# A change to a kernel

A Trainium2 kernel in raw Bass. Each change is traced through the code before it is run; then its result is given, and at the end why.

## The inputs

From the reference program:

~~~python
kernel_name = 'mk_vit_tower_d4_tok_img512_r4_fbfe20'
~~~

The reference program's inputs, by name, type and shape:

~~~text
x: float32 [64, 3, 96, 96]
L0_tok_w: float32 [128, 768]
L0_tok_b: float32 [128]
L0_attn_w_qkv: float32 [384, 128]
L0_attn_w_proj: float32 [128, 128]
L0_attn_b_proj: float32 [128]
L0_attn_ln_gamma: float32 [128]
L0_attn_ln_beta: float32 [128]
L0_ffn_rw: float32 [7, 128]
L0_ffn_rb: float32 [7]
L0_ffn_w1: float32 [8, 128, 512]
L0_ffn_b1: float32 [8, 512]
L0_ffn_w2: float32 [8, 512, 128]
L0_ffn_b2: float32 [8, 128]
L1_attn_W_in: float32 [128, 772]
L1_attn_conv_w: float32 [512, 4]
L1_attn_conv_b: float32 [512]
L1_attn_dt_bias: float32 [4]
L1_attn_A_log: float32 [4]
L1_attn_D_skip: float32 [4]
L1_attn_gnorm_w: float32 [256]
L1_attn_W_out: float32 [256, 128]
L1_attn_n1_g: float32 [128]
L1_attn_n1_b: float32 [128]
L1_attn_ffn_w1: float32 [128, 512]
L1_attn_ffn_b1: float32 [512]
L1_attn_ffn_w2: float32 [512, 128]
L1_attn_ffn_b2: float32 [128]
L1_attn_n3_g: float32 [128]
L1_attn_n3_b: float32 [128]
L1_ffn_Wr: float32 [128, 8]
L1_ffn_br: float32 [8]
L1_ffn_W1: float32 [8, 128, 512]
L1_ffn_b1: float32 [8, 512]
L1_ffn_W2: float32 [8, 512, 128]
L1_ffn_b2: float32 [8, 128]
L2_attn_WQ: float32 [8, 128, 64]
L2_attn_WV: float32 [8, 128, 64]
L2_attn_WU: float32 [512, 128]
L2_ffn_Wg: float32 [128, 8]
L2_ffn_W1: float32 [8, 128, 256]
L2_ffn_b1: float32 [8, 256]
L2_ffn_W2: float32 [8, 256, 128]
L2_ffn_b2: float32 [8, 128]
L3_attn_wq: float32 [8, 64, 16]
L3_attn_wk: float32 [8, 64, 16]
L3_attn_wv: float32 [8, 64, 16]
L3_attn_wo: float32 [128, 512]
L3_attn_gamma: float32 [128]
L3_attn_beta: float32 [128]
L3_ffn_r_w1: float32 [128, 32]
L3_ffn_r_b1: float32 [32]
L3_ffn_r_w2: float32 [32, 3]
L3_ffn_r_b2: float32 [3]
L3_ffn_wq0: float32 [128, 128]
L3_ffn_wk0: float32 [128, 128]
L3_ffn_wv0: float32 [128, 128]
L3_ffn_wo0: float32 [128, 128]
L3_ffn_wq1: float32 [128, 128]
L3_ffn_wk1: float32 [128, 64]
L3_ffn_wv1: float32 [128, 64]
L3_ffn_wo1: float32 [128, 128]
L3_ffn_wq2: float32 [128, 128]
L3_ffn_wk2: float32 [128, 16]
L3_ffn_wv2: float32 [128, 16]
L3_ffn_wo2: float32 [128, 128]
~~~

## The kernel

This version passes the check below. Parts that the changes do not touch are left out, as marked.

~~~python
from contextlib import ExitStack, contextmanager
import numpy as np
import concourse.bass as bass
from concourse import mybir
F32 = mybir.dt.float32
BF16 = mybir.dt.bfloat16
F32R = mybir.dt.float32r
ALU = mybir.AluOpType
ACT = mybir.ActivationFunctionType
AX = mybir.AxisListType.X
BATCH = 64
S = 36
D = 128
# ... lines 14 to 16 left out
P = TB * S
G = -(-BATCH // TB)
NH = 8
HD = 16
SLOT = 32
QUAD = 4
CHUNKS = [(c, min(QUAD, G - c)) for c in range(0, G, QUAD)]
NT = BATCH * S // 128
# ... lines 25 to 27 left out
def steps(eng, step, depth, count=G):
# ... lines 29 to 36 left out
def live(t, k, count=G):
    return not isinstance(t, int) or 0 <= t - k < count
def at_least(eng, sem, value):
    if not isinstance(value, int) or value > 0:
        eng.wait_ge(sem, value)
class Shared:
    pass
def keep_busy(pe, m, psum, n):
    for _ in range(n):
        pe.matmul(psum[:, 0:256], m.ident, m.const[:, 0:256], start=True, stop=True, skip_group_check=True)
class Weights:
    def __init__(self, wv, scale, wqk=None, wo=None, own=None, factors=None):
        self.wqk, self.wv, self.wo, self.scale, self.own, self.factors = wqk, wv, wo, scale, own, factors
        self.fold = factors is not None
@contextmanager
def semaphores(nc, prefix, again=None):
    made = []
    with ExitStack() as ctx:
        def sem(name):
            made.append((again or ctx).enter_context(nc.semaphore(f"{prefix}_{name}")))
            return made[-1]
        yield sem
        if again is None:
            with nc.Block() as block:
                @block.gpsimd
                def _(pool):
                    for s in made:
                        pool.sem_clear(s)
def patch_phase(nc, m, io):
    with ExitStack() as ctx:
        sem = ctx.enter_context(semaphores(nc, "tok"))
        loaded = [sem(f"loaded{c}") for c in range(len(CHUNKS))]
# ... lines 69 to 78 left out
        block = ctx.enter_context(nc.Block())
        @block.sync
        def _(sp):
            sp.dma_start(m.const[:, :], io["const"]).then_inc(w_loaded, 16)
            sp.dma_start(tokw[:, :], io["tokw"]).then_inc(w_loaded, 16)
            for n, (c, k) in enumerate(CHUNKS[0::2]):
                sp.dma_start(pats[:, :, c * P:(c + k) * P], io["patches"][:, :, c * P:(c + k) * P]).then_inc(loaded[2 * n], 16)
# ... lines 86 to 96 left out
            def turn(n):
                c, k = CHUNKS[n]
                pe.wait_ge(biased, n + 1)
                at_least(pe, h_ready, n - 1)
                for g in range(k):
                    mm = pe.transpose(m.bank[2 + n % 2][0:P, g * D:(g + 1) * D],
                                      hT[:, n % 2, g * P:(g + 1) * P], m.ident[:, :])
                mm.then_inc(turned, 1)
# ... lines 105 to 125 left out
        def _(dve):
            for n, (c, k) in enumerate(CHUNKS):
                dve.wait_ge(turned, n + 1)
                dve.tensor_copy(m.H[:, c * D:(c + k) * D], m.bank[2 + n % 2][0:P, 0:k * D]).then_inc(h_ready, 1)
            dve.wait_ge(h_ready, len(CHUNKS))
# ... lines 131 to 139 left out
    depth = 7 if post_norm else 6
    marked = spare and not post_norm
    with ExitStack() as ctx:
        sem = ctx.enter_context(semaphores(nc, name))
        sb = lambda s, shape, dt=F32: ctx.enter_context(nc.sbuf_tensor(f"{name}_{s}", shape, dt))
        w_loaded = sem("w_loaded")
        stat_chain = sem("stat_chain")
        var_eps = sem("var_eps")
        rstd_ready = sem("rstd_ready")
        xn_ready = sem("xn_ready")
        xt_psum = sem("xt_psum")
        xt_ready = sem("xt_ready")
# ... lines 152 to 165 left out
        y_psum = sem("y_psum")
# ... lines 167 to 172 left out
        bn6 = sb("bn6", [P, 2, 6])
        mv = sb("mv", [P, 2, 2])
        ve = sb("ve", [P, 2, 1])
        rstd = sb("rstd", [P, 2, 1])
# ... lines 177 to 181 left out
        shift = sb("shift", [P, 2, NH])
# ... lines 183 to 207 left out
            h_done = sem("h_done")
# ... lines 209 to 218 left out
        block = ctx.enter_context(nc.Block())
        @block.sync
        def _(sp):
            if not w.fold:
                sp.dma_start(wqk[:, :, :], w.wqk).then_inc(w_loaded, 16)
                sp.dma_start(wo[:, :, :], w.wo).then_inc(w_loaded, 16)
            else:
                sp.dma_start(wqk[:, 0, 0:256], w.own).then_inc(w_loaded, 16)
                sp.dma_start(f_in[:, :], w.factors).then_inc(w_loaded, 16)
            if w.wv is not None:
                sp.dma_start(wv[:, :, :], w.wv).then_inc(w_loaded, 16)
            if early is not None:
                early(sp)
# ... lines 232 to 521 left out
def group_statistics(dve, src, bn6, mv, done):
    for c, k in CHUNKS:
        for g in range(c, c + k):
            dve.bn_stats(bn6[:, g, :], src[:, g * D:(g + 1) * D])
        dve.drain()
        for g in range(c, c + k):
            ins = dve.bn_aggr(mv[:, g, :], bn6[:, g, :])
        ins.then_inc(done, 1)
def inverse_deviations(pool, m, mv, rstd, stats_ready, var_eps, rstd_ready):
    for n, (c, k) in enumerate(CHUNKS):
        pool.wait_ge(stats_ready, n + 1)
        r = rstd[:, c:c + k]
        pool.tensor_tensor(r, mv[:, c:c + k, 1:2].rearrange("p g c -> p (g c)"), m.eps[0:P, :].broadcast_to([P, k]), ALU.add).then_inc(var_eps, 1)
        pool.wait_ge(var_eps, n + 1)
        pool.tensor_tensor(r, r, m.mhalf[0:P, :].broadcast_to([P, k]), ALU.pow).then_inc(rstd_ready, 1)
def prepare_phase(nc, m, name, router=None, bias=None, means=False, tiled=False, rows=None, raw_rows=None):
    width, count = (128, NT) if tiled else (P, G)
    with ExitStack() as ctx:
        sem = ctx.enter_context(semaphores(nc, name, m.kept))
# ... lines 541 to 547 stand in the diff
        xt_ready = sem("xt_ready")
        lg_psum = sem("lg_psum")
        done = sem("done")
# ... lines 551 to 557 stand in the diff
        def _(sp):
            if router is not None:
                sp.dma_start(wr[:, :], router).then_inc(w_loaded, 16)
            if raw_rows is not None:
                for c, k in CHUNKS:
                    sp.dma_start(raw_rows[c * P:(c + k) * P, :].rearrange("(g p) d -> p g d", p=P),
                                 m.H[:, c * D:(c + k) * D].rearrange("p (g d) -> p g d", d=D)).then_inc(rows_stored, 16)
            if rows is not None:
                for n, (c, k) in enumerate(CHUNKS):
                    sp.wait_ge(xn_ready, n + 1)
                    sp.dma_start(rows[c * P:(c + k) * P, :].rearrange("(g p) d -> p g d", p=P),
# ... lines 569 to 575 stand in the diff
                pe.wait_ge(w_loaded, 16)
            def route(n):
                c, k = CHUNKS[n]
                pe.wait_ge(xt_ready, n + 1)
# ... lines 580 to 586 stand in the diff
                    mm = pe.transpose(m.bank[n % 2][:, g * P:(g + 1) * P], m.XN[:, (c + g) * D:(c + g + 1) * D], m.ident[0:P, 0:P])
                mm.then_inc(xt_psum, 1)
                if router is not None and n:
                    route(n - 1)
            if router is not None:
# ... lines 592 to 610 stand in the diff
                    dve.tensor_reduce(m.MEANS[:, c * TB:(c + k) * TB], m.XT[:, c * P:(c + k) * P].rearrange("p (b s) -> p b s", s=S),
                                      AX, ALU.add).then_inc(done, 1)
                dve.wait_ge(done, len(CHUNKS))
            if router is not None:
                dve.wait_ge(lg_psum, 1)
                dve.tensor_tensor(m.LG[0:width, 0:count * 8].rearrange("p (g e) -> p g e", e=8),
                                  m.bank[2][0:width, 0:count * 8].rearrange("p (g e) -> p g e", e=8),
                                  bias.unsqueeze(1).broadcast_to([width, count, 8]), ALU.add).then_inc(done, 1)
                dve.wait_ge(done, 1)
# ... lines 620 to 634 left out
def tree_gates(m, sem, sb):
    own, sig = sem("gate_chain"), sem("gate_sigmoid")
# ... lines 637 to 641 left out
    def last(dve):
# ... lines 643 to 646 left out
        for i in range(2):
            up = (left, right)[i][:, :, 0:1]
# ... lines 649 to 653 left out
def best_gates(m, sem, sb, best):
    own, own2, exped, shifted = sem("gate_start"), sem("gate_chain"), sem("gate_exped"), sem("gate_shifted")
    top, tot = sb("top", [128, NT]), sb("tot", [128, NT])
    pr, one, two, tmp = (sb(s, [128, NT, 8]) for s in ("pr", "one", "two", "tmp"))
    shape = [128, NT, 8]
    gate = m.GATE[:, :].rearrange("p (g e) -> p g e", e=8)
    wide = lambda x: x[:, :].unsqueeze(2).broadcast_to(shape)
# ... lines 661 to 686 left out
PARTS = [(0, 0), (0, 1), (1, 0)]
def experts_phase(nc, m, name, w1, w2, b1, func, experts, chunks, b2=None, dst=None, gates=None):
    W, count, blocks = (P, G, CHUNKS) if b2 is None else (128, NT, BLOCKS)
    nb = len(blocks)
    before = 0 if b2 is None else 1
    every = before + experts * nb
    with ExitStack() as ctx:
        sem = ctx.enter_context(semaphores(nc, name))
        sb = lambda s, shape, dt=F32: ctx.enter_context(nc.sbuf_tensor(f"{name}_{s}", shape, dt))
        w1_loaded = [sem("w1_loaded0"), sem("w1_loaded1")]
        loaded = [sem("loaded0"), sem("loaded1")]
        b_loaded = sem("b_loaded")
        hid_psum = sem("hid_psum")
        hid_ready = sem("hid_ready")
        w_high = sem("w_high")
        w_split = sem("w_split")
        x_split = sem("x_split")
        y_psum = sem("y_psum")
        y_used = sem("y_used")
        w1s = sb("w1s", [128, 2, chunks * 128])
        w2s = sb("w2s", [128, 2, chunks * 128])
        b1s = sb("b1s", [128, 2, chunks])
        w1p = sb("w1p", [128, 2, 2, chunks * 128], F32R)
        xp = sb("xp", [128, 2, count * W], F32R)
        hid = sb("hid", [128, 2, chunks, QUAD * W])
# ... lines 712 to 719 left out
            h_done = sem("h_done")
# ... lines 721 to 724 left out
        block = ctx.enter_context(nc.Block())
# ... lines 726 to 759 left out
                def up(n):
                    c0, k = blocks[n]
                    for c in range(chunks):
                        i = n * chunks + c
                        if i >= 4:
                            pe.wait_ge(hid_ready, e * (nb * chunks) + (i - 3))
                        for a, b in PARTS:
                            mm = pe.matmul(m.quad_bank[:, i % 4, 0:k * W], w1p[:, u, a, c * 128:(c + 1) * 128],
                                           xp[:, b, c0 * W:(c0 + k) * W], start=((a, b) == PARTS[0]), stop=((a, b) == PARTS[-1]))
                        mm.then_inc(hid_psum, 1)
                def down(n):
                    c0, k = blocks[n]
                    pe.wait_ge(hid_ready, e * (nb * chunks) + (n + 1) * chunks)
                    if n == 0:
                        at_least(pe, y_used, e * nb + before)
                    elif n > 1:
                        pe.wait_ge(y_used, e * nb + (n - 1 + before))
                    for g in range(k):
                        for c in range(chunks):
                            mm = pe.matmul(m.bank[n % 2][0:W, g * D:(g + 1) * D], hid[:, n % 2, c, g * W:(g + 1) * W],
                                           w2s[:, u, c * 128:(c + 1) * 128], start=(c == 0), stop=(c == chunks - 1))
                    mm.then_inc(y_psum, 1)
# ... lines 782 to 894 left out
ES = 8
ROUTE = {}
for _name, _width in (("before", P), ("ones", 8 * G), ("full", NT), ("tile", 43), ("slot", 128), ("high", 2 * G), ("low", 2 * G), ("real", 1)):
# ... lines 898 to 900 left out
def sorted_experts_phase(nc, m, name, io, func, chunks, best, stored, x_rows, y_rows):
    hid_n = chunks * 128
# ... lines 903 to 906 left out
    with ExitStack() as ctx:
        sem = ctx.enter_context(semaphores(nc, name))
        sb = lambda s, shape, dt=F32: ctx.enter_context(nc.sbuf_tensor(f"{name}_{s}", shape, dt))
# ... lines 910 to 913 left out
        kept = lambda n: m.kept.enter_context(nc.semaphore(f"{name}_{n}"))
        gathered = [kept(f"gathered{b}") for b in range(XB)]
        scattered = [kept(f"scattered{b}") for b in range(YB)]
        xt_psum, xt_ready = sem("xt_psum"), sem("xt_ready")
        staged, hid_psum, hid_ready = sem("staged"), sem("hid_psum"), sem("hid_ready")
        y_psum, y_done = sem("y_psum"), sem("y_done")
        loaded = [sem(f"loaded{n}") for n in range(len(CHUNKS))]
        h_done = sem("h_done")
        rt = sb("rt", [128, ROUTE_WIDTH])
        const = lambda n, p=P: rt[0:p, ROUTE[n][0]:ROUTE[n][0] + ROUTE[n][1]]
# ... lines 924 to 930 left out
        one = [sb(f"one{k}", [P, ES, G]) for k in range(best)]
        both = sb("both", [P, ES, G]) if best == 2 else one[0]
# ... lines 933 to 945 left out
        src = sb("src", [128, tiles], mybir.dt.uint32)
        dst = sb("dst", [128, tiles], mybir.dt.uint32)
# ... lines 948 to 951 left out
        hid = sb("hid", [128, 2, hid_n])
        ys = sb("ys", [128, YB, D])
        y = sb("y", [P, best, G * D])
        block = ctx.enter_context(nc.Block())
        em = lambda x: x[:, :, :].rearrange("p e g -> p g e")
        shape = [P, G, ES]
        wide = lambda x: x.unsqueeze(2).broadcast_to(shape)
# ... lines 959 to 1010 left out
            def turn(j):
                pe.wait_ge(gathered[j % XB], 16 * (j // XB + 1))
                at_least(pe, xt_ready, j - 1)
                pe.transpose(m.bank[2 + j % 2][:, 0:128], xs[:, j % XB, :], m.ident[:, :]).then_inc(xt_psum, 1)
            def up(j):
                pe.wait_ge(xt_ready, j + 1)
                pe.wait_ge(staged, j + 1)
                for h in range(halves):
                    at_least(pe, hid_ready, j * halves + h - 3)
                    for c in range(2):
                        n = (2 * h + c) * 128
                        mm = pe.matmul(m.quad_bank[:, (j * halves + h) % 4, c * 128:(c + 1) * 128], w1t[:, j % 3, n:n + 128],
                                       xT[:, j % 2, :], start=True, stop=True)
                    mm.then_inc(hid_psum, 1)
            def down(j):
                pe.wait_ge(hid_ready, (j + 1) * halves)
                at_least(pe, y_done, j - 1)
                for c in range(chunks):
                    mm = pe.matmul(m.bank[j % 2][:, 0:D], hid[:, j % 2, c * 128:(c + 1) * 128], w2t[:, j % 3, c * 128:(c + 1) * 128],
                                   start=(c == 0), stop=(c == chunks - 1))
                mm.then_inc(y_psum, 1)
# ... lines 1032 to 1054 left out
        def _(dve):
# ... lines 1056 to 1158 left out
            for n, (c, k) in enumerate(CHUNKS):
                dve.wait_ge(loaded[n], 16 * best * (1 + (c + k == G)))
                for i in range(best):
                    if i:
                        dve.wait_ge(h_done, n * best + i)
                    for g in range(c, c + k):
                        rows = last if g == G - 1 else P
                        h = m.H[0:rows, g * D:(g + 1) * D]
                        ins = dve.scalar_tensor_tensor(out=h, in0=y[0:rows, i, g * D:(g + 1) * D], scalar=gate[0:rows, i, g:g + 1],
# ... lines 1168 to 1174 left out
def time_steps(nc, m):
    with ExitStack() as ctx:
        sb = lambda s, shape: ctx.enter_context(nc.sbuf_tensor(f"dt_{s}", shape, F32))
        sem = ctx.enter_context(semaphores(nc, "dt", m.kept))
        own = sem("chain")
# ... lines 1180 to 1183 left out
        block = ctx.enter_context(nc.Block())
        @block.scalar
        def _(act):
            act.activation(a[:, :], m.small("A_log"), ACT.Exp).then_inc(exped, 1)
            act.wait_ge(absolute, 1)
            act.activation(u[:, :], r[:, :], ACT.Exp, scale=-1.0).then_inc(exped, 1)
# ... lines 1190 to 1206 left out
def state_space_phase(nc, m, io):
    with ExitStack() as ctx:
        sem = ctx.enter_context(semaphores(nc, "ss"))
        sb = lambda s, shape, dt=F32: ctx.enter_context(nc.sbuf_tensor(f"ss_{s}", shape, dt))
# ... lines 1211 to 1228 left out
        y_psum = sem("y_psum")
# ... lines 1230 to 1239 left out
        stats = sem("stats")
        eps_added = sem("eps_added")
        rstd_ready = sem("rstd_ready")
        normed = sem("normed")
# ... lines 1244 to 1249 stand in the diff
        half = sb("half", [128, 20])
        wtap = sb("wtap", [128, TAPS, 512])
# ... lines 1252 to 1272 left out
        bn6 = sb("bn6", [P, 2, 6])
        mv = sb("mv", [P, 2, 2])
        ve = sb("ve", [P, 2, 1])
# ... lines 1276 to 1282 stand in the diff
            for dst, src in ((win, io["ss_win"]), (ch, io["ss_ch"]), (drow, io["ss_drow"])):
                sp.dma_start(dst[:, :], src).then_inc(w_loaded, 16)
            sp.dma_start(wout[:, :, :], io["ss_wout"]).then_inc(w_loaded, 16)
            sp.dma_start(wtap[:, :, :], io["ss_taps"]).then_inc(w_loaded, 16)
        @block.gpsimd
        def _(pool):
            def step(t, par):
                q = 1 - par
                if live(t, 1):
                    g = t - 1
                    at_least(pool, z_psum, g - 1)
                    pool.tensor_copy(xTs[:, q, :], m.XT[:, bass.ts(g, P)]).then_inc(xts_ready, 1)
                if live(t, 5):
                    g = t - 5
                    pool.wait_ge(normed, g + 1)
                    at_least(pool, t_psum, g - 1)
                    pool.tensor_tensor(tt[:, q, :], yt[:, q, :], m.row("n1_g"), ALU.mult).then_inc(scaled, 1)
                    pool.wait_ge(scaled, g * 3 + 1)
                    pool.tensor_tensor(tt[:, q, :], tt[:, q, :], m.row("n1_b"), ALU.add).then_inc(scaled, 1)
                    pool.wait_ge(scaled, g * 3 + 2)
                    pool.tensor_tensor(m.T[:, bass.ts(g, D)], tt[:, q, :], m.row("ffn_b2"), ALU.add).then_inc(scaled, 1)
# ... lines 1304 to 1328 left out
        def _(pe):
            pe.wait_ge(w_loaded, 80)
            pe.wait_ge(prepared, 4)
            def step(t, par):
# ... lines 1333 to 1354 left out
                if live(t, 3):
# ... lines 1356 to 1362 left out
                    mm.then_inc(y_psum, 1)
# ... lines 1364 to 1377 left out
                        mm = pe.matmul(o_bank[0:P, 0:D], yT[:, c * P:(c + 1) * P], wout[:, c, :], start=(c == 0), stop=(c == 1))
                    mm.then_inc(o_psum, 1)
# ... lines 1380 to 1386 stand in the diff
        def _(act):
            act.wait_ge(prepared, 4)
            def step(t, par):
                q = 1 - par
                if live(t, 2):
# ... lines 1392 to 1399 left out
                    act.activation(xc[:, par, :], m.bank[3][0:P, 0:CW + P], ACT.Copy).then_inc(xc_ready, 1)
                    act.wait_ge(z_psum, g + 1)
                    at_least(act, yz_ready, g - 1)
                    act.activation(zs[:, par, :], m.bank[1][0:P, 0:CW], ACT.Tanh, scale=0.5).then_inc(z_tanh, 1)
                if live(t, 4):
# ... lines 1405 to 1407 left out
                    act.activation(yT[:, :], m.bank[0][:, 0:2 * P], ACT.Copy).then_inc(yt_ready, 1)
                if live(t, 0):
# ... lines 1410 to 1412 left out
                    for c in range(4):
                        x = m.bank[2][:, c * P:(c + 1) * P]
                        act.activation(cv[:, par, c, :], x, ACT.Identity, scale=0.5, bias=half[:, 16 + c:17 + c])
                        th_c = act.activation(th[:, par, c, :], x, ACT.Tanh, scale=0.5, bias=half[:, 16 + c:17 + c])
# ... lines 1417 to 1421 left out
                    at_least(act, ssq_ready, g)
                    act.activation(sq[:, :], yz[:, q, :], ACT.Square, accum_out=ssq[:, q, :]).then_inc(ssq_ready, 1)
# ... lines 1424 to 1430 stand in the diff
            dve.memset(xp[:, :, :, 0:TAPS - 1].rearrange("p a b k -> p (a b) k"), 0.0).then_inc(prepared, 1)
            dve.wait_ge(w_loaded, 80)
            dve.tensor_tensor(wtap[:, :, :], wtap[:, :, :], win[:, CW:CW + 512].unsqueeze(1).broadcast_to([128, TAPS, 512]),
# ... lines 1434 to 1437 left out
            dve.drain().then_inc(prepared, 1)
            dve.wait_ge(prepared, 4)
            def step(t, par):
                q = 1 - par
                if live(t, 0):
                    g = t
                    at_least(dve, xbc_psum, g - 1)
                    dve.tensor_scalar(xp[:, par, :, TAPS - 1:PADDED], m.XT[:, bass.ts(g, P)].rearrange("p (b s) -> p b s", s=S),
                                      1.0, None, ALU.mult).then_inc(padded, 1)
                if live(t, 1):
                    g = t - 1
                    dve.wait_ge(cv_ready, g + 1)
                    at_least(dve, xc_psum, g - 1)
                    dve.scalar_tensor_tensor(out=sx[:, q, :, :].rearrange("p c j -> p (c j)"), in0=th[:, q, :, :].rearrange("p c j -> p (c j)"),
                                             scalar=1.0, in1=cv[:, q, :, :].rearrange("p c j -> p (c j)"), op0=ALU.add, op1=ALU.mult).then_inc(silu, 1)
# ... lines 1453 to 1458 stand in the diff
                    at_least(dve, mix_ready, g)
                    dve.tensor_tensor(cbm[:, :], xc[:, par, CW:CW + P], m.upto, ALU.mult).then_inc(masked, 1)
                    at_least(dve, y_psum, g - 1)
                    dve.tensor_tensor(xdt[:, par, :].rearrange("p (n c) -> p n c", n=NS), xc[:, par, 0:CW].rearrange("p (n c) -> p n c", n=NS),
                                      m.DT[:, bass.ds(g * 8, NS)].unsqueeze(2).broadcast_to([P, NS, 64]), ALU.mult).then_inc(xdt_ready, 1)
                    dve.wait_ge(decay, g + 1)
                    dve.wait_ge(masked, g + 1)
                    dve.tensor_tensor(M[:, par, :, :], L[:, :, :], cbm[:, :].unsqueeze(1).broadcast_to([P, NS, P]), ALU.mult).then_inc(mix_ready, 1)
# ... lines 1467 to 1469 left out
                if live(t, 5):
                    g = t - 5
                    dve.wait_ge(rstd_ready, g + 1)
                    dve.tensor_scalar(yt[:, q, :], yt[:, q, :], mv[:, q, 0:1], rstd[:, q, :], ALU.subtract, ALU.mult).then_inc(normed, 1)
                if live(t, 3):
                    g = t - 3
                    dve.wait_ge(y_psum, g + 1)
# ... lines 1477 to 1484 left out
                if live(t, 4):
# ... lines 1486 to 1488 left out
                    at_least(dve, normed, g - 1)
                    at_least(dve, scaled, (g - 2) * 3 + 1) if not isinstance(t, int) or g > 1 else None
                    dve.scalar_tensor_tensor(out=yt[:, par, :], in0=o_bank[0:P, 0:D], scalar=rms[:, par, :],
                                             in1=m.XN[:, bass.ts(g, D)], op0=ALU.mult, op1=ALU.add).then_inc(sum_ready, 1)
                    dve.wait_ge(sum_ready, g + 1)
                    at_least(dve, eps_added, g - 1)
                    dve.bn_stats(bn6[:, par, :], yt[:, par, :]).then_inc(stats, 1)
# ... lines 1496 to 1542 stand in the diff
    while real % parts:
        parts += 1
    part = real // parts
    with ExitStack() as ctx:
        sem = ctx.enter_context(semaphores(nc, "bn", m.kept))
        sb = lambda s, shape: ctx.enter_context(nc.sbuf_tensor(f"bn_{s}", shape, F32))
        own = sem("own")
        stats_ready = sem("stats_ready")
        pool_own = sem("pool_own")
        rstd_ready = sem("rstd_ready")
# ... lines 1553 to 1556 left out
        bn6, mv, ve, rstd = sb("bn6", [128, parts, 6]), sb("mv", [128, 2]), sb("ve", [128, 1]), sb("rstd", [128, 1])
        scale, shift = sb("scale", [128, 1]), sb("shift", [128, 1])
        block = ctx.enter_context(nc.Block())
        @block.gpsimd
        def _(pool):
            pool.wait_ge(stats_ready, 1)
            pool.tensor_tensor(ve[:, :], mv[:, 1:2], m.eps, ALU.add).then_inc(pool_own, 1)
            pool.wait_ge(pool_own, 1)
            pool.tensor_tensor(rstd[:, :], ve[:, :], m.mhalf, ALU.pow).then_inc(rstd_ready, 1)
        @block.tensor
        def _(pe):
            for n, (c, k) in enumerate(CHUNKS):
                pe.wait_ge(relued, n + 1)
                at_least(pe, h_ready, n - 1)
                for g in range(k):
                    mm = pe.transpose(m.bank[n % 2][0:P, g * D:(g + 1) * D], m.YT[:, (c + g) * P:(c + g + 1) * P], m.ident[:, :])
                mm.then_inc(turned, 1)
        @block.scalar
        def _(act):
            act.wait_ge(affine_ready, 1)
            for n, (c, k) in enumerate(CHUNKS):
                y = m.YT[:, c * P:(c + k) * P]
                act.activation(y, y, ACT.Relu, scale=scale[:, :], bias=shift[:, :]).then_inc(relued, 1)
# ... lines 1580 to 1595 left out
SETS = 3
# ... lines 1597 to 1602 left out
def routes_phase(nc, m):
    B = G * TB
    with ExitStack() as ctx:
        sem = ctx.enter_context(semaphores(nc, "rt", m.kept))
        sb = lambda s, shape: ctx.enter_context(nc.sbuf_tensor(f"rt_{s}", shape, F32))
        psum = sem("psum")
        hid_ready = sem("hid_ready")
        shifted = sem("shifted")
        exped = sem("exped")
        own = sem("own")
        chosen = sem("chosen")
        placed = sem("placed")
        const = lambda n, p=B: m.rw[0:p, RW[n][0]:sum(RW[n])]
        hid = sb("hid", [128, B])
        lg, pr, one, tmp = (sb(n, [B, 1, SETS]) for n in ("lg", "pr", "one", "tmp"))
# ... lines 1618 to 1624 left out
        block = ctx.enter_context(nc.Block())
        wide = lambda x: x[:, :].unsqueeze(2).broadcast_to([B, 1, SETS])
# ... lines 1627 to 1643 left out
        def _(act):
            act.wait_ge(m.rw_loaded, 16)
            act.wait_ge(psum, 1)
            act.activation(hid[:, :], m.bank[0][:, 0:B], ACT.Relu, scale=1.0 / S, bias=const("b1", 128)).then_inc(hid_ready, 1)
            act.wait_ge(shifted, 1)
            act.activation(pr[:, 0, :], lg[:, 0, :], ACT.Exp).then_inc(exped, 1)
# ... lines 1650 to 1685 left out
def routed_attention_phase(nc, m, name, io, rows, stored, out):
    scale = HD ** -0.5
# ... lines 1688 to 1690 left out
    depth = 4
    with ExitStack() as ctx:
        sem = ctx.enter_context(semaphores(nc, name))
        sb = lambda s, shape, dt=F32: ctx.enter_context(nc.sbuf_tensor(f"{name}_{s}", shape, dt))
        kept = lambda n: m.kept.enter_context(nc.semaphore(f"{name}_{n}"))
# ... lines 1696 to 1701 left out
        xt_psum, xt_ready = sem("xt_psum"), sem("xt_ready")
# ... lines 1703 to 1708 left out
        y_psum, y_done = sem("y_psum"), sem("y_done")
# ... lines 1710 to 1719 left out
        shift = sb("shift", [P, 2, NH])
# ... lines 1721 to 1733 left out
        block = ctx.enter_context(nc.Block())
        @block.sync
        def _(sp):
            def load(j, dst, src, loaded, used_up, cols):
                if 0 <= j < NG:
                    e = sp.value_load(m.SET_OF[0:1, j:j + 1], min_val=0, max_val=SETS - 1)
                    if j > 1:
                        sp.wait_ge(used_up, j - 1)
                    sp.dma_start(dst[:, j % 2, :], src[bass.ds(e, 1)].rearrange("e p n -> p (e n)")).then_inc(loaded[j % 2], 16)
            for j in range(NG + 3):
                load(j, wqk, io[name + "_wqk"], wqk_loaded, qk_psum, 512)
                load(j - 1, wv, io[name + "_wv"], wv_loaded, v_psum, 128)
                load(j - 3, wo, io[name + "_wo"], wo_loaded, y_psum, 256)
# ... lines 1747 to 1860 left out
        def _(act):
# ... lines 1862 to 1867 left out
            def exponentials(g, u, half):
# ... lines 1869 to 1871 left out
                for n in range(4 * half, 4 * half + 4):
                    e = act.activation(E[:, u, n, :], scores[:, n // tiles, n % tiles, :], ACT.Exp, scale=scale,
                                       bias=shift[:, u, n:n + 1], accum_out=total[:, u, n:n + 1])
# ... lines 1875 to 1949 left out
def build(nc, io, out):
    with ExitStack() as ctx:
        m = Shared()
        m.kept = ctx
        m.bank = [ctx.enter_context(nc.psum_tensor(f"bank{b}", [128, 512], F32)) for b in range(4)]
        m.quad_bank = ctx.enter_context(nc.psum_tensor("quad_bank", [128, 4, 512], F32))
        m.H = ctx.enter_context(nc.sbuf_tensor("H", [P, G * D], F32))
        m.const = ctx.enter_context(nc.sbuf_tensor("const", list(io["const"].shape), F32))
        m.cols = ctx.enter_context(nc.sbuf_tensor("cols", list(io["cols"].shape), F32))
        m.rows = ctx.enter_context(nc.sbuf_tensor("rows", list(io["rows"].shape), F32))
        m.bconst = ctx.enter_context(nc.sbuf_tensor("bconst", list(io["bconst"].shape), BF16))
        m.XN = ctx.enter_context(nc.sbuf_tensor("XN", [P, G * D], F32))
        m.row = lambda n, p=P: m.rows[0:p, ROWS.index(n) * D:(ROWS.index(n) + 1) * D]
        m.small = lambda n, w=8, p=P: m.row("small", p)[:, SMALL[n]:SMALL[n] + w]
        m.rank = m.small("rank", p=128)
        m.XT = ctx.enter_context(nc.sbuf_tensor("XT", [128, G * P], F32))
        m.LG = ctx.enter_context(nc.sbuf_tensor("LG", [128, G * 8], F32))
        m.TLG = m.LG[:, 0:NT * 8].rearrange("p (t e) -> p t e", e=8)
        m.GATE = ctx.enter_context(nc.sbuf_tensor("GATE", [128, NT * 8], F32))
        m.ident = m.const[:, 0:128]
        m.mhalf = m.const[:, 128:129]
        m.eps = m.const[:, 129:130]
# ... lines 1972 to 1981 stand in the diff
        m.ROW_OF = ctx.enter_context(nc.sbuf_tensor("ROW_OF", [P, 2, NG], mybir.dt.uint32))
        m.SET_OF = ctx.enter_context(nc.sbuf_tensor("SET_OF", [1, NG], mybir.dt.int32))
        m.MEANS = ctx.enter_context(nc.sbuf_tensor("MEANS", [128, G * TB], F32))
# ... lines 1985 to 1988 left out
        m.col = lambda n: m.cols[:, COLS.index(n):COLS.index(n) + 1]
# ... lines 1990 to 1992 left out
        prepare_phase(nc, m, "p0", io["f0_router"], m.small("rb0", p=128), tiled=True)
        experts_phase(nc, m, "f0", io["f0_w1"], io["f0_w2"], io["f0_b1"], ACT.Gelu, 8, 4, io["f0_b2"], gates=tree_gates)
# ... lines 1995 to 2004 stand in the diff
        prepare_phase(nc, m, "p3", io["f2_router"], m.small("none", p=128), tiled=True)
        experts_phase(nc, m, "f2", io["f2_w1"], io["f2_w2"], io["f2_b1"], ACT.Gelu_apprx_tanh, 8, 2, io["f2_b2"], gates=lambda *a: best_gates(*a, 2))
        w = Weights(None, 64 ** -0.5, own=io["a2_own"], factors=io["a2_factors"])
# ... lines 2008 to 2010 left out
        rows = nc.dram_tensor("a3_rows", (G * P, 2 * D), F32).ap()
        stored = prepare_phase(nc, m, "p4", means=True, rows=rows[:, 0:D], raw_rows=rows[:, D:2 * D])
# ... lines 2013 to 2019 left out
def head_rows(w):
    z = np.zeros((2, 4, SLOT, w.shape[1]), w.dtype)
    z[:, :, 0:HD] = w.reshape(2, 4, HD, w.shape[1])
    return z.reshape(2, 128, w.shape[1]).transpose(1, 0, 2)
def laid_out(a):
    f = np.float32
    x = a["x"]
    pad = np.zeros((G * TB, 3, 6, 16, 6, 16), f)
    pad[:BATCH] = x.reshape(BATCH, 3, 6, 16, 6, 16)
    pats = pad.transpose(1, 3, 5, 0, 2, 4).reshape(KC, 128, G * P).transpose(1, 0, 2)
# ... lines 2030 to 2037 stand in the diff
    const[0:P, 131:131 + P] = same & (tok[:, None] > tok[None, :])
    const[0:P, 131 + P:131 + 2 * P] = same & (tok[:, None] <= tok[None, :])
# ... lines 2040 to 2044 left out
    small = np.zeros(D, f)
# ... lines 2046 to 2048 left out
    rows = [a["L0_attn_b_proj"], a["L0_attn_ln_gamma"], a["L0_attn_ln_beta"], small] + [a["L1_attn_" + n] for n in ("n1_g", "n1_b", "n3_g", "n3_b", "ffn_b2")]
# ... lines 2050 to 2073 left out
    for n, w1, b1, w2, b2 in (("f0", "L0_ffn_w1", "L0_ffn_b1", "L0_ffn_w2", "L0_ffn_b2"),
                              ("f1", "L1_ffn_W1", "L1_ffn_b1", "L1_ffn_W2", "L1_ffn_b2"),
                              ("f2", "L2_ffn_W1", "L2_ffn_b1", "L2_ffn_W2", "L2_ffn_b2")):
        e, hid = a[b1].shape
# ... lines 2078 to 2161 left out
~~~

## The check

Each version is built for the chip and then run in the instruction-level simulator with its race detector on. The run must end, and the outputs must be finite and agree with the reference within bounds. A version can fail by a data race, a semaphore race, a deadlock, NaN or inf, wrong values, a read of memory that it has not written, or a refusal by the build. The simulator fills memory that was never written with NaN and refuses most reads of bytes that still belong to an earlier tile. The race detector takes semaphore waits and drains, with what follows from them, as order. Queue order serves between TensorE's matmuls and transposes, except in the row-tile case below; on another engine it does not order a compute instruction's write after an earlier compute instruction's read, whatever the distance. It also counts as data races, when nothing orders them, two engines on one PSUM bank and 32-partition quadrant, reads included; two matmuls from different row tiles of one tiling mode into one bank and quadrant; and two Pool instructions in which different Q7 cores both read or both write the same 16 partitions, the cores being counted from each operand's start partition. A wait on an engine's compute instruction covers its earlier compute instructions. Most reads of SBUF or PSUM bytes last written under another tensor's name are refused, padding included.

## Change 1, to the kernel above

~~~diff
--- before.py
+++ after.py
@@ -541,7 +541,7 @@
         sb = lambda s, shape, dt=F32: ctx.enter_context(nc.sbuf_tensor(f"{name}_{s}", shape, dt))
         w_loaded = sem("w_loaded")
         stats_ready = sem("stats_ready")
-        var_eps = sem("var_eps")
+        steps_done = sem("steps_done")
         rstd_ready = sem("rstd_ready")
         xn_ready = sem("xn_ready")
         xt_psum = sem("xt_psum")
@@ -551,7 +551,7 @@
         rows_stored = sem("rows_stored") if rows is not None else None
         bn6 = sb("bn6", [P, G, 6])
         mv = sb("mv", [P, G, 2])
-        rstd = sb("rstd", [P, G])
+        scale, shift = sb("scale", [P, G]), sb("shift", [P, G])
         wr = sb("wr", [128, 8]) if router is not None else None
         block = ctx.enter_context(nc.Block())
         @block.sync
@@ -569,7 +569,16 @@
                                  m.XN[:, c * D:(c + k) * D].rearrange("p (g d) -> p g d", d=D)).then_inc(rows_stored, 16)
         @block.gpsimd
         def _(pool):
-            inverse_deviations(pool, m, mv, rstd, stats_ready, var_eps, rstd_ready)
+            for n, (c, k) in enumerate(CHUNKS):
+                col = lambda i: mv[:, c:c + k, i:i + 1].rearrange("p g c -> p (g c)")
+                r, b = scale[:, c:c + k], shift[:, c:c + k]
+                pool.wait_ge(stats_ready, n + 1)
+                pool.tensor_tensor(r, col(1), m.eps[0:P, :].broadcast_to([P, k]), ALU.add).then_inc(steps_done, 1)
+                pool.wait_ge(steps_done, n * 3 + 1)
+                pool.tensor_tensor(r, r, m.mhalf[0:P, :].broadcast_to([P, k]), ALU.pow).then_inc(steps_done, 1)
+                pool.tensor_tensor(b, col(0), m.minus[0:P, :].broadcast_to([P, k]), ALU.mult).then_inc(steps_done, 1)
+                pool.wait_ge(steps_done, n * 3 + 3)
+                pool.tensor_tensor(b, b, r, ALU.mult).then_inc(rstd_ready, 1)
         @block.tensor
         def _(pe):
             if router is not None:
@@ -580,7 +589,9 @@
                 for t in range(c * P // width, min((c + k) * P // width, count)):
                     mm = pe.matmul(m.bank[2][0:width, t * 8:(t + 1) * 8], m.XT[:, t * width:(t + 1) * width], wr[:, :], start=True, stop=True)
                 return mm
+            keep_busy(pe, m, m.quad_bank[:, 0, :], 10)
             for n, (c, k) in enumerate(CHUNKS):
+                keep_busy(pe, m, m.quad_bank[:, 0, :], 1)
                 pe.wait_ge(xn_ready, n + 1)
                 at_least(pe, xt_ready, n - 1)
                 for g in range(k):
@@ -592,19 +603,23 @@
                 route(len(CHUNKS) - 1).then_inc(lg_psum, 1)
         @block.scalar
         def _(act):
-            for n, (c, k) in enumerate(CHUNKS):
+            def copy(n):
+                c, k = CHUNKS[n]
                 act.wait_ge(xt_psum, n + 1)
                 act.activation(m.XT[:, c * P:(c + k) * P], m.bank[n % 2][:, 0:k * P], ACT.Copy).then_inc(xt_ready, 1)
+            for n, (c, k) in enumerate(CHUNKS):
+                act.wait_ge(rstd_ready, n + 1)
+                for g in range(c, c + k):
+                    ins = act.activation(m.XN[:, g * D:(g + 1) * D], m.H[:, g * D:(g + 1) * D], ACT.Identity,
+                                         scale=scale[:, g:g + 1], bias=shift[:, g:g + 1])
+                ins.then_inc(xn_ready, 1)
+                if n:
+                    copy(n - 1)
+            copy(len(CHUNKS) - 1)
         @block.vector
         def _(dve):
             group_statistics(dve, m.H, bn6, mv, stats_ready)
-            dve.wait_ge(stats_ready, len(CHUNKS))
-            for n, (c, k) in enumerate(CHUNKS):
-                dve.wait_ge(rstd_ready, n + 1)
-                for g in range(c, c + k):
-                    ins = dve.tensor_scalar(m.XN[:, g * D:(g + 1) * D], m.H[:, g * D:(g + 1) * D], mv[:, g, 0:1],
-                                            rstd[:, g:g + 1], ALU.subtract, ALU.mult)
-                ins.then_inc(xn_ready, 1)
+            dve.wait_ge(xn_ready, len(CHUNKS))
             if means:
                 for n, (c, k) in enumerate(CHUNKS):
                     dve.wait_ge(xt_ready, n + 1)
@@ -1244,6 +1259,7 @@
         scaled = sem("scaled")
         t_psum = sem("t_psum")
         t_ready = sem("t_ready")
+        t_split = sem("t_split")
         win = sb("win", [128, 6 * 128])
         wout = sb("wout", [128, 2, D])
         ch = sb("ch", [128, 24])
@@ -1276,7 +1292,7 @@
         rstd = sb("rstd", [P, 2, 1])
         tt = sb("tt", [P, 2, D])
         seg_bank, y_bank, o_bank, t_bank = (m.quad_bank[:, b, :] for b in range(4))
-        depth = 7
+        depth = 8
         block = ctx.enter_context(nc.Block())
         @block.sync
         def _(sp):
@@ -1380,7 +1396,7 @@
                 if live(t, 6):
                     g = t - 6
                     pe.wait_ge(scaled, g * 3 + 2)
-                    at_least(pe, t_ready, g)
+                    at_least(pe, t_split, g)
                     pe.transpose(t_bank[:, 0:P], tt[:, par, :], m.ident[0:P, 0:P]).then_inc(t_psum, 1)
             steps(pe, step, depth)
         @block.scalar
@@ -1424,7 +1440,7 @@
                 if live(t, 6):
                     g = t - 6
                     act.wait_ge(t_psum, g + 1)
-                    act.activation(m.XT[:, bass.ts(g, P)], t_bank[:, 0:P], ACT.Copy).then_inc(t_ready, 1)
+                    act.activation(m.XP[:, 0, bass.ts(g, P)], t_bank[:, 0:P], ACT.Copy).then_inc(t_ready, 1)
             steps(act, step, depth)
         @block.vector
         def _(dve):
@@ -1453,6 +1469,10 @@
                     at_least(dve, seg_psum, g - 1)
                     dve.tensor_tensor(cum[:, q, :, :], m.upto.unsqueeze(1).broadcast_to([P, NS, P]),
                                       m.DTA[:, bass.ds(g * 8, NS)].unsqueeze(2).broadcast_to([P, NS, P]), ALU.mult).then_inc(cum_ready, 1)
+                if live(t, 7):
+                    g = t - 7
+                    dve.wait_ge(t_ready, g + 1)
+                    dve.tensor_tensor(m.XP[:, 1, bass.ts(g, P)], t_bank[:, 0:P], m.XP[:, 0, bass.ts(g, P)], ALU.subtract).then_inc(t_split, 1)
                 if live(t, 2):
                     g = t - 2
                     dve.wait_ge(xc_ready, g + 1)
@@ -1496,47 +1516,180 @@
                     dve.drain()
                     dve.bn_aggr(mv[:, par, :], bn6[:, par, :]).then_inc(stats, 1)
             steps(dve, step, depth)
-def close_phase(nc, m):
+def ffn_phase(nc, m, io, rows):
+    nb = len(CHUNKS)
+    hid_n = 4 * 128
     with ExitStack() as ctx:
-        sem = ctx.enter_context(semaphores(nc, "cl", m.kept))
-        sb = lambda s, shape: ctx.enter_context(nc.sbuf_tensor(f"cl_{s}", shape, F32))
-        stats_ready = sem("stats_ready")
-        var_eps = sem("var_eps")
-        rstd_ready = sem("rstd_ready")
-        normed = sem("normed")
-        scaled = sem("scaled")
+        sem = ctx.enter_context(semaphores(nc, "fs", m.kept))
+        sb = lambda s, shape, dt=F32: ctx.enter_context(nc.sbuf_tensor(f"fs_{s}", shape, dt))
+        w1_loaded, loaded = sem("w1_loaded"), sem("loaded")
+        w_high, w_split = sem("w_high"), sem("w_split")
         moved = sem("moved")
-        h_done = sem("h_done")
-        bn6, mv, rstd = sb("bn6", [P, G, 6]), sb("mv", [P, G, 2]), sb("rstd", [P, G])
+        hid_psum, hid_ready, y_psum, t_sum = sem("hid_psum"), sem("hid_ready"), sem("y_psum"), sem("t_sum")
+        t_stats, t_steps, t_rstd, t_normed, t_scaled = sem("t_stats"), sem("t_steps"), sem("t_rstd"), sem("t_normed"), sem("t_scaled")
+        h_sum, h_stats, h_steps, h_rstd = sem("h_sum"), sem("h_stats"), sem("h_steps"), sem("h_rstd")
+        xn_ready, xt_psum, xt_ready, lg_psum, lg_ready = sem("xn_ready"), sem("xt_psum"), sem("xt_ready"), sem("lg_psum"), sem("lg_ready")
+        rows_stored = sem("rows_stored")
+        w1s, w2s = sb("w1s", [128, hid_n]), sb("w2s", [128, hid_n])
+        b1s = sb("b1s", [128, 4])
+        wr = sb("wr", [128, 8])
+        w1p = sb("w1p", [128, 2, hid_n], F32R)
+        hid = sb("hid", [128, 2, 4, QUAD * P])
+        t_bn, h_bn = sb("t_bn", [P, G, 6]), sb("h_bn", [P, G, 6])
+        t_mv, h_mv = sb("t_mv", [P, G, 2]), sb("h_mv", [P, G, 2])
+        t_scale, h_scale = sb("t_scale", [P, G]), sb("h_scale", [P, G])
+        t_shift, h_shift = sb("t_shift", [P, G]), sb("h_shift", [P, G])
         wide = lambda row, k: m.row(row).unsqueeze(1).broadcast_to([P, k, D])
         block = ctx.enter_context(nc.Block())
+        @block.sync
+        def _(sp):
+            sp.dma_start(w1s[:, :], io["fs_w1"].rearrange("e p n -> (e p) n")).then_inc(w1_loaded, 16)
+            sp.dma_start(b1s[:, :], io["fs_b1"].rearrange("e p n -> (e p) n")).then_inc(loaded, 16)
+            sp.dma_start(w2s[:, :], io["fs_w2"].rearrange("e p n -> (e p) n")).then_inc(loaded, 16)
+            sp.dma_start(wr[:, :], io["f1_router"]).then_inc(loaded, 16)
+            for n, (c, k) in enumerate(CHUNKS):
+                sp.wait_ge(xn_ready, n + 1)
+                sp.dma_start(rows[c * P:(c + k) * P, :].rearrange("(g p) d -> p g d", p=P),
+                             m.XN[:, c * D:(c + k) * D].rearrange("p (g d) -> p g d", d=D)).then_inc(rows_stored, 16)
         @block.gpsimd
         def _(pool):
-            inverse_deviations(pool, m, mv, rstd, stats_ready, var_eps, rstd_ready)
-            for n, (c, k) in enumerate(CHUNKS):
-                pool.wait_ge(normed, n + 1)
-                x = m.T[:, c * D:(c + k) * D].rearrange("p (g d) -> p g d", d=D)
-                pool.tensor_tensor(x, x, wide("n3_g", k), ALU.mult).then_inc(scaled, 1)
+            pool.wait_ge(w1_loaded, 16)
+            pool.tensor_tensor(w1p[:, 0, :], w1s[:, :], m.one.broadcast_to([128, hid_n]), ALU.mult).then_inc(w_high, 1)
+            pool.wait_ge(w_high, 1)
+            pool.tensor_tensor(w1p[:, 1, :], w1s[:, :], w1p[:, 0, :], ALU.subtract).then_inc(w_split, 1)
+            def scale_shift(n, mv, scale, shift, stats, own, ready):
+                c, k = CHUNKS[n]
+                col = lambda i: mv[:, c:c + k, i:i + 1].rearrange("p g c -> p (g c)")
+                s, b = scale[:, c:c + k], shift[:, c:c + k]
+                pool.wait_ge(stats, n + 1)
+                pool.tensor_tensor(s, col(1), m.eps[0:P, :].broadcast_to([P, k]), ALU.add).then_inc(own, 1)
+                pool.wait_ge(own, n * 3 + 1)
+                pool.tensor_tensor(s, s, m.mhalf[0:P, :].broadcast_to([P, k]), ALU.pow).then_inc(own, 1)
+                pool.tensor_tensor(b, col(0), m.minus[0:P, :].broadcast_to([P, k]), ALU.mult).then_inc(own, 1)
+                pool.wait_ge(own, n * 3 + 3)
+                pool.tensor_tensor(b, b, s, ALU.mult).then_inc(ready, 1)
+            for s in range(nb + 4):
+                if 0 <= s - 2 < nb:
+                    scale_shift(s - 2, t_mv, t_scale, t_shift, t_stats, t_steps, t_rstd)
+                if 0 <= s - 3 < nb:
+                    scale_shift(s - 3, h_mv, h_scale, h_shift, h_stats, h_steps, h_rstd)
+                if 0 <= s - 2 < nb:
+                    c, k = CHUNKS[s - 2]
+                    pool.wait_ge(t_normed, s - 1)
+                    x = m.T[:, c * D:(c + k) * D].rearrange("p (g d) -> p g d", d=D)
+                    pool.tensor_tensor(x, x, wide("n3_g", k), ALU.mult).then_inc(t_scaled, 1)
+        @block.tensor
+        def _(pe):
+            def up(n):
+                c0, k = CHUNKS[n]
+                for c in range(4):
+                    i = n * 4 + c
+                    if i >= 4:
+                        pe.wait_ge(hid_ready, i - 3)
+                    for a, b in PARTS:
+                        mm = pe.matmul(m.quad_bank[:, i % 4, 0:k * P], w1p[:, a, c * 128:(c + 1) * 128],
+                                       m.XP[:, b, c0 * P:(c0 + k) * P], start=((a, b) == PARTS[0]), stop=((a, b) == PARTS[-1]))
+                    mm.then_inc(hid_psum, 1)
+            def down(n):
+                c0, k = CHUNKS[n]
+                pe.wait_ge(hid_ready, (n + 1) * 4)
+                if n > 1:
+                    pe.wait_ge(t_sum, n - 1)
+                for g in range(k):
+                    for c in range(4):
+                        mm = pe.matmul(m.bank[n % 2][0:P, g * D:(g + 1) * D], hid[:, n % 2, c, g * P:(g + 1) * P],
+                                       w2s[:, c * 128:(c + 1) * 128], start=(c == 0), stop=(c == 3))
+                mm.then_inc(y_psum, 1)
+            def turn(n):
+                c, k = CHUNKS[n]
+                pe.wait_ge(xn_ready, n + 1)
+                at_least(pe, xt_ready, n)
+                for g in range(k):
+                    mm = pe.transpose(m.bank[3][:, g * P:(g + 1) * P], m.XN[:, (c + g) * D:(c + g + 1) * D], m.ident[0:P, 0:P])
+                mm.then_inc(xt_psum, 1)
+            def route(n):
+                c, k = CHUNKS[n]
+                pe.wait_ge(xt_ready, n + 1)
+                for g in range(c, c + k):
+                    mm = pe.matmul(m.bank[2][0:P, g * 8:(g + 1) * 8], m.XT[:, g * P:(g + 1) * P], wr[:, :], start=True, stop=True)
+                mm.then_inc(lg_psum, 1)
+            keep_busy(pe, m, m.quad_bank[:, 0, :], 10)
+            pe.wait_ge(w_split, 1)
+            pe.wait_ge(loaded, 48)
+            for s in range(nb + 4):
+                if s < nb:
+                    up(s)
+                if 0 <= s - 4 < nb:
+                    turn(s - 4)
+                if 0 <= s - 1 < nb:
+                    down(s - 1)
+                if 0 <= s - 4 < nb:
+                    route(s - 4)
+        @block.scalar
+        def _(act):
+            act.wait_ge(loaded, 48)
+            def gelu(n):
+                c0, k = CHUNKS[n]
+                for c in range(4):
+                    act.wait_ge(hid_psum, n * 4 + c + 1)
+                    if n > 1 and c == 0:
+                        act.wait_ge(y_psum, n - 1)
+                    act.activation(hid[:, n % 2, c, 0:k * P], m.quad_bank[:, (n * 4 + c) % 4, 0:k * P], ACT.Gelu,
+                                   bias=b1s[:, c:c + 1]).then_inc(hid_ready, 1)
+            def norm(n, dst, src, scale, shift, ready, normed):
+                c, k = CHUNKS[n]
+                act.wait_ge(ready, n + 1)
+                for g in range(c, c + k):
+                    a = act.activation(dst[:, g * D:(g + 1) * D], src[:, g * D:(g + 1) * D], ACT.Identity,
+                                       scale=scale[:, g:g + 1], bias=shift[:, g:g + 1])
+                a.then_inc(normed, 1)
+            for s in range(nb + 4):
+                if 0 <= s - 4 < nb:
+                    norm(s - 4, m.XN, m.H, h_scale, h_shift, h_rstd, xn_ready)
+                if s < nb:
+                    gelu(s)
+                if 0 <= s - 4 < nb:
+                    c, k = CHUNKS[s - 4]
+                    act.wait_ge(xt_psum, s - 3)
+                    act.activation(m.XT[:, c * P:(c + k) * P], m.bank[3][:, 0:k * P], ACT.Copy).then_inc(xt_ready, 1)
+                if 0 <= s - 2 < nb:
+                    norm(s - 2, m.T, m.T, t_scale, t_shift, t_rstd, t_normed)
         @block.vector
         def _(dve):
-            group_statistics(dve, m.T, bn6, mv, stats_ready)
             for c, k in CHUNKS:
                 h = m.H[:, c * D:(c + k) * D].rearrange("p (g d) -> p g d", d=D)
                 ins = dve.tensor_tensor(h, h, wide("n3_b", k), ALU.add)
             ins.then_inc(moved, 1)
-            dve.wait_ge(stats_ready, len(CHUNKS))
-            for n, (c, k) in enumerate(CHUNKS):
-                dve.wait_ge(rstd_ready, n + 1)
+            dve.wait_ge(moved, 1)
+            def statistics(n, src, bn6, mv, done):
+                c, k = CHUNKS[n]
                 for g in range(c, c + k):
-                    x = m.T[:, g * D:(g + 1) * D]
-                    ins = dve.tensor_scalar(x, x, mv[:, g, 0:1], rstd[:, g:g + 1], ALU.subtract, ALU.mult)
-                ins.then_inc(normed, 1)
-            dve.wait_ge(moved, 1)
-            for n, (c, k) in enumerate(CHUNKS):
-                dve.wait_ge(scaled, n + 1)
-                h = m.H[:, c * D:(c + k) * D]
-                dve.tensor_tensor(h, h, m.T[:, c * D:(c + k) * D], ALU.add).then_inc(h_done, 1)
-            dve.wait_ge(h_done, len(CHUNKS))
+                    dve.bn_stats(bn6[:, g, :], src[:, g * D:(g + 1) * D])
+                dve.drain()
+                for g in range(c, c + k):
+                    ins = dve.bn_aggr(mv[:, g, :], bn6[:, g, :])
+                ins.then_inc(done, 1)
+            for s in range(nb + 4):
+                if 0 <= s - 2 < nb:
+                    c, k = CHUNKS[s - 2]
+                    dve.wait_ge(y_psum, s - 1)
+                    x = m.T[:, c * D:(c + k) * D]
+                    dve.tensor_tensor(x, x, m.bank[(s - 2) % 2][0:P, 0:k * D], ALU.add).then_inc(t_sum, 1)
+                    dve.wait_ge(t_sum, s - 1)
+                    statistics(s - 2, m.T, t_bn, t_mv, t_stats)
+                if 0 <= s - 3 < nb:
+                    c, k = CHUNKS[s - 3]
+                    dve.wait_ge(t_scaled, s - 2)
+                    h = m.H[:, c * D:(c + k) * D]
+                    dve.tensor_tensor(h, h, m.T[:, c * D:(c + k) * D], ALU.add).then_inc(h_sum, 1)
+                    dve.wait_ge(h_sum, s - 2)
+                    statistics(s - 3, m.H, h_bn, h_mv, h_stats)
+            dve.wait_ge(lg_psum, nb)
+            dve.tensor_tensor(m.LG[0:P, 0:G * 8].rearrange("p (g e) -> p g e", e=8),
+                              m.bank[2][0:P, 0:G * 8].rearrange("p (g e) -> p g e", e=8),
+                              m.small("br").unsqueeze(1).broadcast_to([P, G, 8]), ALU.add).then_inc(lg_ready, 1)
+            dve.wait_ge(lg_ready, 1)
+    return rows_stored
 def batch_norm_phase(nc, m):
     real = BATCH * S
     parts = -(-real // 512)
@@ -1972,10 +2125,12 @@
         m.inv_cw = m.const[:, 130:131]
         m.later = m.const[0:P, 131:131 + P]
         m.one = m.const[:, 131 + 2 * P:132 + 2 * P]
+        m.minus = m.const[:, 132 + 2 * P:133 + 2 * P]
         m.upto = m.const[0:P, 131 + P:131 + 2 * P]
         m.T = ctx.enter_context(nc.sbuf_tensor("T", [P, G * D], F32))
         m.DT = ctx.enter_context(nc.sbuf_tensor("DT", [P, G * 8], F32))
         m.DTA = ctx.enter_context(nc.sbuf_tensor("DTA", [P, G * 8], F32))
+        m.XP = ctx.enter_context(nc.sbuf_tensor("XP", [128, 2, G * P], F32R))
         m.YT = ctx.enter_context(nc.sbuf_tensor("YT", [128, G * P], F32))
         m.rw = ctx.enter_context(nc.sbuf_tensor("rw", list(io["rt_w"].shape), F32))
         m.rw_loaded = ctx.enter_context(nc.semaphore("rw_loaded"))
@@ -1995,10 +2150,8 @@
         prepare_phase(nc, m, "p1", io["ss_router"], m.small("dt_bias"))
         time_steps(nc, m)
         state_space_phase(nc, m, io)
-        experts_phase(nc, m, "fs", io["fs_w1"], io["fs_w2"], io["fs_b1"], ACT.Gelu, 1, 4, None, m.T)
-        close_phase(nc, m)
         x_rows, y_rows = (nc.dram_tensor(f"f1_{n}", (G * P, D), F32).ap() for n in ("x_rows", "y_rows"))
-        stored = prepare_phase(nc, m, "p2", io["f1_router"], m.small("br"), rows=x_rows)
+        stored = ffn_phase(nc, m, io, x_rows)
         sorted_experts_phase(nc, m, "f1", io, ACT.Gelu, 4, 1, stored, x_rows, y_rows)
         w = Weights(None, 64 ** -0.5, io["a1_wqk"], io["a1_wo"])
         attention_phase(nc, m, "a1", w, hd=64)
@@ -2030,8 +2183,9 @@
     r = {}
     r["patches"] = pats
     r["tokw"] = a["L0_tok_w"].T.reshape(KC, 128, D).transpose(1, 0, 2).reshape(128, KC * D)
-    const = np.zeros((128, 132 + 2 * P), f)
+    const = np.zeros((128, 133 + 2 * P), f)
     const[:, 131 + 2 * P] = 1.0
+    const[:, 132 + 2 * P] = -1.0
     tok = np.arange(P)
     same = tok[:, None] // S == tok[None, :] // S
     const[:, 130] = 1.0 / CW
~~~

### Trace

1. The hunks, in order.
- prepare: `var_eps` becomes `steps_done`; `rstd` becomes `scale`, `shift` [P, G].
- prepare Pool: four ops per chunk; reads `mv`, `m.minus`.
- prepare PE: `keep_busy` into `quad_bank[:, 0]`.
- prepare ACT: writes `m.XN` from `m.H`, increments `xn_ready`, interleaves `copy`.
- prepare DVE: normalisation removed, `wait_ge(xn_ready, len(CHUNKS))` added.
- state space: `t_split`, depth 8; PE waits `t_split`; ACT writes `m.XP[:, 0]` (F32R); DVE stage 7 writes `m.XP[:, 1]` from `t_bank`.
- `ffn_phase` replaces `experts_phase("fs")`, `close_phase`, `prepare_phase("p2")`; banks 0 to 3, `quad_bank`; semaphores in `m.kept`.
- build: `m.minus`, `m.XP`; `const` gains a column of -1.

2. Constants. The line with `TB` is left out. `NT` = 64·36/128 = 18. With P ≤ 128 and `k * P` ≤ 512 the natural value is TB = 3: P = 108, G = 22, CHUNKS (0,4), (4,4) … (20,2), nb = 6. `G * 8` = 176 ≥ `NT * 8` = 144 agrees with `m.TLG`.

3. prepare Pool. Per chunk `steps_done` gains 3: n = 0 waits 1 and 3, n = 5 waits 16 and 18. The wait for `n*3+3` needs both pow and mult; the wait for `n*3+1` can only be met by the add. `b = mean·(-1)·rstd`, so `x·scale + shift = (x - mean)·rstd`. Do pow and the `m.minus` mult, with no wait between them, make a Q7-core race? Every operand starts at partition 0 with P partitions, so core k keeps partitions 16k to 16k+15 in both. The Trainium skill, "GPSIMD Engine Reference", warns of reads of partitions another core wrote; none occurs here. `m.minus` arrives with `m.const` in the patch phase.

4. prepare ACT, PE, DVE. ACT order: norm 0, norm 1, copy 0, norm 2, copy 1 … copy 5. Copy n needs `xt_psum` n+1; the transposes of chunk n need `xn_ready` n+1 and `xt_ready` n-1. Chunk 2: `xn_ready` 3 comes after copy 0, and `xt_ready` 1 is copy 0; `route(1)` needs copy 1, which needs only transposes 1. No cycle forms. `rstd_ready` comes from the last Pool op, covering `r`. `keep_busy` writes `quad_bank[:, 0, 0:256]`, and no printed line of this phase has another engine touch it. In "p4" SP reads `m.H` alongside ACT, reads only. The removed `stats_ready` wait is implied by `xn_ready` = 6.

5. State space, `t_bank`. PE transpose g waits `t_split` ≥ g, that is the DVE read of g-1, which waited `t_ready` ≥ g, the ACT read of g-1. ACT reads after `t_psum` g+1, DVE after `t_ready` g+1, so the three engines take the bank in turn. g = 0: no wait, ACT, then DVE at t = 7. g = 21: PE at t = 27 waits `t_split` 21, given at DVE t = 27 (g = 20); DVE g = 21 runs at t = 28, which depth 8 supplies if `steps` runs count+depth-1 trips; its body is left out.

6. A cycle at stage 7? DVE at step t waits for ACT's stage 6 of step t-1. PE's stage 6 ends step t and waits DVE stage 7 of step t. Before that DVE stage come `xbc_psum` g-1, `cv_ready` t, `xc_psum`, `seg_psum`, all counts from step t-1 or earlier by their indices. ACT's stage 6 of t-1 needs PE's of t-1, which needs DVE's of t-1: the chain runs backwards in t. `scaled` g*3+2 comes from Pool's step t-1. The DVE op has one PSUM input, as "PSUM — Partial Sum Buffer" in the Trainium skill requires. On an F32R destination from ScalarE the Trainium skill does not say; the lines that fill `xp` in `experts_phase` are left out. All 22 groups of both halves of `m.XP` are written before `ffn_phase`. The removed write to `m.XT` also removes a write over data DVE and Pool read.

7. ffn PE and ACT. Order PE: up0; up1, down0; … s=4: up4, turn0, down3, route0. ACT s=4: norm h0, gelu4, copy0, norm t2.
- `up` i ≥ 4 waits `hid_ready` i-3: gelu of i-4, same bank i%4. For i = 0 to 3, `keep_busy` is earlier on the same engine.
- gelu n writes `hid[:, n%2]` after `y_psum` n-1 = down(n-2). gelu4 needs down2, issued at s=3.
- down n waits `t_sum` n-1 for `bank[n%2]`: down3 waits the DVE add of chunk 1 (DVE s=3), which needs down1.
- turn n waits `xt_ready` n, the copy of n-1 out of `bank[3]`; route0 waits copy0, which follows gelu4, whose up4 is already issued.
- Last trips: s=9 has turn5, route5; `lg_psum` reaches 6, and DVE reads `bank[2]` only then. Widths: 4·108 = 432 and 4·128 = 512 fit a bank.

8. ffn chain across engines, chunk 0. DVE s=2: `t_sum` 1, `t_stats` 1. Pool s=2: `t_rstd` 1, then waits `t_normed` 1. ACT s=2 ends with norm t0, after gelu2 (needs up2, down0). Pool scales, `t_scaled` 1. DVE s=3: add for chunk 1, then `h_sum` 1, `h_stats` 1. Pool s=3: t-shift 1, h-shift 0, waits `t_normed` 2 (ACT s=3). ACT s=4 waits `h_rstd` 1, already given before that Pool wait. up(s) on PE needs gelu(s-1) only. Each wait points at the same or an earlier s with its producer unblocked. Last chunk: `t_normed` 6 at ACT s=7, `h_rstd` 6 at Pool s=8, `xn_ready` 6 at ACT s=9.

9. In-place hazards. ACT overwrites `m.T` chunk n after `t_rstd`, which follows `t_stats`, which follows the drain after `bn_stats`. DVE's `bn_stats` follows `wait_ge(t_sum, s - 1)`. `m.H` is updated after `wait_ge(moved, 1)`, and ACT reads it after `h_rstd`. `m.XN` and `m.XT` are written per chunk once. `t_steps` and `h_steps` are separate, each counting as in step 3. `loaded` is waited only at its full 48, `w1_loaded` at 16. `w_split` follows `w_high`.

10. Values and hand-over. Old: T += ffn(XT), T = LN(T)·n3_g, H += n3_b + T, XN = LN(H), LG = XT·router + br. New lines compute the same, assuming the old single-expert path added ungated; those lines are left out. `rows_stored` gains 16·6 = 96 as in prepare; its waiter is left out.

11. Resources. `m.XP` adds 2·2376·4 = 19,008 bytes per partition for the whole kernel; the total cannot be formed from the printed lines. Kept semaphores: +25 for "fs", −7 ("cl") and −9 ("p2"), net +9; the total is not printed.

12. Weighing. No certain fault appears in the printed lines. Possible ones are a build refusal for SBUF space, semaphores or the ScalarE F32R write, then an unseen cycle at stage 7. The riskiest new access is the three-engine use of `t_bank`, closed by `at_least(pe, t_split, g)` and `dve.wait_ge(t_ready, g + 1)`. The forecast is a pass.

Verdict before the run: it passes the check (chance of passing: 66 in 100).

### Result

The version passed the check. It also gave the right result on a Trainium2 chip.

## Why change 1 passed

A near version failed with a data race:

~~~text
PsumBankConflict: PSUM bank conflict (core 0): PE WRITE(quad_bank) and the earlier DVE READ(quad_bank) both use PSUM bank 7, partitions 0-31, and nothing orders them: the earlier instruction is DVE instruction #680 and engine PE is only synchronized with DVE instructions through #679.
Prior Instruction I-5047 : DVE TensorTensor wait:S[ss_t_ready]>=1 out=[dt.float32r@XP_set+2376:[[4752, 128], [1, 108]]] in=[dt.float32@quad_bank_set+1536:[[2048, 128], [1, 108]], dt.float32r@XP_set:[[4752, 128], [1, 108]]] op=AluOpType.subtract  update:S[ss_t_split]++1
[cut]
~~~

From that version to this one:

~~~diff
--- before.py
+++ after.py
@@ -1397,6 +1397,6 @@
                     g = t - 6
                     pe.wait_ge(scaled, g * 3 + 2)
-                    at_least(pe, t_split, g - 1)
-                    pe.transpose(t_bank[:, par * P:(par + 1) * P], tt[:, par, :], m.ident[0:P, 0:P]).then_inc(t_psum, 1)
+                    at_least(pe, t_split, g)
+                    pe.transpose(t_bank[:, 0:P], tt[:, par, :], m.ident[0:P, 0:P]).then_inc(t_psum, 1)
             steps(pe, step, depth)
         @block.scalar
@@ -1441,5 +1441,5 @@
                     g = t - 6
                     act.wait_ge(t_psum, g + 1)
-                    act.activation(m.XP[:, 0, bass.ts(g, P)], t_bank[:, par * P:(par + 1) * P], ACT.Copy).then_inc(t_ready, 1)
+                    act.activation(m.XP[:, 0, bass.ts(g, P)], t_bank[:, 0:P], ACT.Copy).then_inc(t_ready, 1)
             steps(act, step, depth)
         @block.vector
@@ -1461,8 +1461,4 @@
                     dve.tensor_scalar(xp[:, par, :, TAPS - 1:PADDED], m.XT[:, bass.ts(g, P)].rearrange("p (b s) -> p b s", s=S),
                                       1.0, None, ALU.mult).then_inc(padded, 1)
-                if live(t, 7):
-                    g = t - 7
-                    dve.wait_ge(t_ready, g + 1)
-                    dve.tensor_tensor(m.XP[:, 1, bass.ts(g, P)], t_bank[:, q * P:(q + 1) * P], m.XP[:, 0, bass.ts(g, P)], ALU.subtract).then_inc(t_split, 1)
                 if live(t, 1):
                     g = t - 1
@@ -1474,4 +1470,8 @@
                     dve.tensor_tensor(cum[:, q, :, :], m.upto.unsqueeze(1).broadcast_to([P, NS, P]),
                                       m.DTA[:, bass.ds(g * 8, NS)].unsqueeze(2).broadcast_to([P, NS, P]), ALU.mult).then_inc(cum_ready, 1)
+                if live(t, 7):
+                    g = t - 7
+                    dve.wait_ge(t_ready, g + 1)
+                    dve.tensor_tensor(m.XP[:, 1, bass.ts(g, P)], t_bank[:, 0:P], m.XP[:, 0, bass.ts(g, P)], ALU.subtract).then_inc(t_split, 1)
                 if live(t, 2):
                     g = t - 2
~~~

The exposed place is `t_bank`, the fourth bank of `quad_bank` (bank 7 in the message). The change gives it three users in `state_space_phase`: the PE transpose, the ACT copy into `m.XP[:, 0]`, and the new DVE subtract into `m.XP[:, 1]`. The deciding rule is in the check, the message and the Trainium skill, "PSUM — Partial Sum Buffer": two engines on one bank and 32-partition quadrant must be ordered, even on disjoint columns.

`at_least(pe, t_split, g)` holds transpose g until the DVE read of group g-1 has finished. That read waited on `t_ready` ≥ g, so the ACT read is covered too. ACT waits `t_psum` g+1 and DVE waits `t_ready` g+1, so the engines take the bank in turn.

The near version split the bank by columns, `t_bank[:, par * P:(par + 1) * P]`, and waited `t_split` g-1. For g = 1 that value is 0 and `at_least` emits no wait. The message names I-5047, the DVE subtract of group 0 (`ss_t_ready>=1`, offset 1536 = 3·512). The message is cut before it names the PE write. Of the transposes into `t_bank`, only transpose 1 is unordered against that read: transpose 0 precedes it through `t_psum` and `t_ready`, and transpose 2 waits for `t_split` ≥ 1. Transpose 1 writes the other column range of the same bank, 108 to 215. The skill page reports such collisions as errors on trn2; no chip run of the near version is shown.

The trace in hindsight. Step 11 is false in its semaphore count. `ffn_phase` makes 24 kept semaphores, not 25, and "p2" made 10 with `rows_stored`, not 9, so the net is 24 − 7 − 10 = +7, not +9. The miscount did not affect the result. Step 5 decided it: it chained `t_split` g, `t_ready` g+1 and `t_psum` g+1 over `t_bank`, and step 12 named `at_least(pe, t_split, g)` as the closing line, which the near version's failure confirms. Step 2 guessed TB = 3; the message's 108 and 4752 = 2·22·108 confirm it. Steps 5 (`steps`), 6 (stage order, F32R writes), 10 (old expert path, `rows_stored` waiter) and 11 (totals) rested on left-out lines. The pass and the right result on the chip settle SBUF space, the semaphore count, the ScalarE write to F32R, depth 8 and the cycle feared at stage 7.

To carry over. When a change adds a later reader on another engine to a PSUM bank, check that the next PE write is ordered after that reader's read of the bank, as here by a wait for its semaphore at the count of the previous group. Alternating column ranges inside one bank does not replace that wait.
